# A change to a kernel

A Trainium2 kernel in raw Bass. Each change is traced through the code before it is run; then its result is given, and at the end why.

## The inputs

From the reference program:

~~~python
kernel_name = 'mk_vit_tower_cls_d2_tok_img1024_r4_274b4b'
~~~

The reference program's inputs, by name, type and shape:

~~~text
x: float32 [64, 3, 64, 64]
cls_tok: float32 [1, 1, 256]
L0_tok_W: float32 [768, 256]
L0_attn_Wr: float32 [256, 256]
L0_attn_Wk: float32 [256, 256]
L0_attn_Wv: float32 [256, 256]
L0_attn_Wo: float32 [256, 256]
L0_attn_r_mu: float32 [256]
L0_attn_k_mu: float32 [256]
L0_attn_v_mu: float32 [256]
L0_attn_w: float32 [256]
L0_attn_u: float32 [256]
L0_ffn_gate_w: float32 [1024, 256]
L0_ffn_up_w: float32 [1024, 256]
L0_ffn_down_w: float32 [256, 1024]
L0_ffn_s_in: float32 [1]
L0_ffn_s_in_down: float32 [1]
L1_attn_Wq: float32 [256, 1024]
L1_attn_Wk: float32 [256, 1024]
L1_attn_Wv: float32 [256, 1024]
L1_attn_Wo: float32 [1024, 256]
L1_attn_bo: float32 [256]
L1_ffn_gate_w: float32 [64, 256]
L1_ffn_gate_b: float32 [64]
L1_ffn_w1: float32 [64, 176, 256]
L1_ffn_w2: float32 [64, 256, 176]
L1_ffn_w3: float32 [64, 176, 256]
L1_ffn_ws1: float32 [352, 256]
L1_ffn_ws2: float32 [256, 352]
L1_ffn_ws3: float32 [352, 256]
~~~

## The kernel

This version passes the check below. Parts that the changes do not touch are left out, as marked.

~~~python
from contextlib import ExitStack
import concourse.bass as bass
from concourse import mybir
F32 = mybir.dt.float32
BF16 = mybir.dt.bfloat16
F32R = mybir.dt.float32r
I32 = mybir.dt.int32
U32 = mybir.dt.uint32
ALU = mybir.AluOpType
ACT = mybir.ActivationFunctionType
AX = mybir.AxisListType
RMAX = bass.bass_isa.ReduceOp.max
P = 128
B, T, D = 64, 17, 256
N = B * T
NT = -(-N // P)
DC = D // P
CH = 4
CW = N // CH
CB = B // CH
PF = 768 // P
I0 = 1024
IC = I0 // P
BLK = 16
NBW = 2048 // BLK
NHB = I0 // BLK
E_MAGIC = 2.0 ** 20
Q_MAGIC = 2.0 ** 22
Q_FLOOR = Q_MAGIC * (1.0 + 2.0 ** -7)
# ... lines 30 to 33 left out
GT = 16
GW = 4 * T
SLOT = 32
# ... lines 37 to 42 left out
def rows(t):
    return min(P, N - t * P)
def bc(ap, axis, n):
    a = ap.unsqueeze(axis)
    shape = list(a.shape)
    shape[axis] = n
    return a.broadcast_to(shape)
# ... lines 50 to 69 left out
    def cut(self, shape, dt=F32):
        n = 1
        for x in shape[1:]:
            n *= x
        words = n if dt != BF16 else -(-n // 2)
        a = self.tile[0:shape[0], self.at:self.at + words]
        self.at += words
        assert self.at <= self.words, (self.at, self.words)
        if dt != F32:
            a = a.bitcast(dt)[:, 0:n]
        if len(shape) == 3:
            a = a.rearrange("p (a b) -> p a b", a=shape[1])
        if len(shape) == 4:
            a = a.rearrange("p (a b c) -> p a b c", a=shape[1], b=shape[2])
        return a
def build(nc, A, out):
    with ExitStack() as ctx:
# ... lines 87 to 92 left out
        ps = ctx.enter_context(nc.psum_tensor("ps", [P, 8, 512], F32))
# ... lines 94 to 97 left out
        ident_bf = sb("ident_bf", [P, P], BF16)
        stats = sb("stats", [P, NT, 6])
        mv = sb("mv", [P, NT, 2])
# ... lines 101 to 105 left out
        wT = [sb("wgT", [P, DC, I0], BF16), sb("wuT", [P, DC, I0], BF16), sb("wdT", [P, IC, D], BF16)]
        gsc = sb("gsc", [P, 5])
        gs6 = sb("gs6", [P, 5])
        gin = sb("gin", [P, 5])
        gil = sb("gil", [P, 5])
        alp = sb("alp", [P, 3])
# ... lines 112 to 115 left out
        before = sb("before", [P, P], BF16)
# ... lines 117 to 121 left out
        reg1 = Region(early.enter_context(nc.sbuf_tensor("region1", [P, R1W], F32)), R1W)
# ... lines 123 to 127 left out
        wraw = [reg1.cut([P, 2048]) for _ in range(3)]
# ... lines 129 to 131 left out
        wsc = reg1.cut([P, 3, NBW])
        wscm = reg1.cut([P, NBW], BF16)
        wscb = reg1.cut([P, NBW], BF16)
        R2W = 28000
        reg2 = Region(early.enter_context(nc.sbuf_tensor("region2", [P, R2W], F32)), R2W)
# ... lines 137 to 146 left out
        mix = [reg2.cut([P, DC, N]) for _ in range(3)]
# ... lines 148 to 154 left out
        sA = [reg2.cut([P, N]) for _ in range(2)]
        sB = [reg2.cut([P, N]) for _ in range(2)]
        reg2.restart()
        xsc = reg2.cut([P, 3, 3 * D])
        xam = reg2.cut([P, NT, D // BLK])
        xss = reg2.cut([P, 3, NT, D // BLK])
        xsm = reg2.cut([P, NT, D // BLK], BF16)
        xsb = reg2.cut([P, NT, D // BLK], BF16)
# ... lines 163 to 176 stand in the diff
        vT = reg2.cut([P, B, SLOT])
        vp = [reg2.cut([P, GT, P]) for _ in range(2)]
        sc = reg2.cut([P, 2 * GT, SLOT])
        prT = reg2.cut([P, 2 * GT, SLOT])
        pbd = [reg2.cut([P, 2 * GT, GW]) for _ in range(2)]
        attnT = reg2.cut([P, HP, N])
# ... lines 183 to 187 left out
        wpair = [reg1.cut([P, 3, DC, P]) for _ in range(2)]
# ... lines 189 to 191 left out
        shared_w = [reg1.cut([P, DC, SI]) for _ in range(2)]
# ... lines 193 to 198 left out
        w13 = [reg1.cut([P, DC, 2 * EI]) for _ in range(4)]
        w2 = [reg1.cut([EH, 2, D]) for _ in range(4)]
# ... lines 201 to 218 left out
        shg = [reg2.cut([P, CW]) for _ in range(3)]
        shu = [reg2.cut([P, CW]) for _ in range(3)]
        onehot = [reg2.cut([P, CAP, NT], BF16) for _ in range(2)]
        cols = [reg2.cut([P, NT, 5], BF16) for _ in range(2)]
        slw = [reg2.cut([P, 1]) for _ in range(4)]
        slf = [reg2.cut([P, 1]) for _ in range(4)]
        sld = [reg2.cut([P, 1]).bitcast(U32) for _ in range(4)]
        sli = [reg2.cut([P, 1]).bitcast(U32) for _ in range(4)]
        xb = [reg2.cut([P, D]) for _ in range(4)]
        es = [reg2.cut([P, EI]) for _ in range(2)]
# ... lines 229 to 281 left out
        ln_tr, ln_nT = ({k: sem(f"{x}{k}") for k in (0, 2, 3)} for x in ("ln_tr", "ln_nT"))
# ... lines 283 to 294 left out
        s_wdiv = sem("s_wdiv")
# ... lines 296 to 298 left out
        s_hdiv = sem("s_hdiv")
        s_habs = sem("s_habs")
# ... lines 301 to 306 left out
        s_wq = sem("s_wq")
        s_alp = sem("s_alp")
        s_wtr = sem("s_wtr")
        s_wT = sem("s_wT")
# ... lines 311 to 313 left out
        s_gu = sem("s_gu")
        s_gate = sem("s_gate")
        s_hid = sem("s_hid")
        s_hq = sem("s_hq")
        s_htr = sem("s_htr")
        s_hqT = sem("s_hqT")
        s_down = sem("s_down")
        s_h2 = sem("s_h2")
# ... lines 322 to 394 left out
        LN_PARTS = [(0, 6), (6, NT)]
        RKV = [(1, 0), (2, 0), (1, 1), (2, 1), (0, 0), (0, 1)]
        MIXED = {1: 2, 2: 4, 0: 6}
        wqb = [wq4, wq4b, wq4]
        groups = [(0, 2), (2, 4), (4, 6), (6, 8), (8, 9)]
        @block.sync
        def _(sp):
# ... lines 402 to 423 left out
            sp.wait_ge(s_wT, 6)
# ... lines 425 to 443 left out
            for t in range(NT):
                sp.wait_ge(ln_xn[3], t + 1)
                sp.dma_start(x_rows[t * P:t * P + rows(t), :], xn[0:rows(t), t, :]).then_inc(s_xrow, 16)
# ... lines 447 to 477 left out
        def _(pool):
# ... lines 479 to 481 left out
            nc.gpsimd.memset(mv[:, :, :], 1.0).then_inc(s_const, 1)
# ... lines 483 to 487 left out
            nc.gpsimd.tensor_copy(ident_bf[:, :], ident[:, :]).then_inc(s_ident, 1)
# ... lines 489 to 493 left out
            def ln(k, part):
                a, b = LN_PARTS[part]
                pool.wait_ge(ln_pow, 2 * k + part + 1)
# ... lines 497 to 517 left out
            pool.wait_ge(s_down, NT)
# ... lines 519 to 521 left out
            nc.gpsimd.memset(sc[:, :, T:SLOT], 0.0).then_inc(s_zero, 1)
# ... lines 523 to 526 left out
            nc.gpsimd.tensor_tensor(h[:, :, :], h[:, :, :], bc(bo, 1, NT), ALU.add).then_inc(s_hbo, 1)
# ... lines 528 to 559 left out
            def add(e, m):
# ... lines 561 to 566 left out
                nc.gpsimd.indirect_dma_start(
                    out=y_rows[m % 2], out_offset=bass.IndirectOffsetOnAxis(ap=sld[m], axis=0), in_=yb[m], in_offset=None,
                    bounds_check=last_row, oob_is_err=False, compute_op=ALU.add).then_inc(s_add[m % 2], 16)
            def pool_step(n, m):
                if not isinstance(n, int) or 0 <= n + 3 < E:
                    gather(n + 3, (m + 3) % 4)
                if not isinstance(n, int) or 0 <= n - 2 < E:
                    add(n - 2, (m - 2) % 4)
# ... lines 575 to 577 left out
        def _(pe):
            def ln(k, lo=0, hi=len(groups)):
                pe.wait_ge(s_ident, 2)
                for g in range(lo, hi):
                    a, b = groups[g]
                    pe.wait_ge(ln_xn[k], b)
                    if g >= 2:
                        pe.wait_ge(ln_nT[k] if k < 2 else ln_low[k], g - 1)
                    for t in range(a, b):
                        for c in range(DC):
                            last = nc.tensor.transpose(
                                ps[:, g % 2, c * 256 + (t - a) * P:c * 256 + (t - a) * P + rows(t)],
                                xn[0:rows(t), t, c * P:(c + 1) * P], ident[0:rows(t), 0:rows(t)])
# ... lines 591 to 598 left out
            for t in range(NT):
                if t % 3 == 0:
                    pe.wait_ge(s_patch[t // 3], 16)
                if t >= 8:
                    pe.wait_ge(s_h0, t - 7)
                for c in range(PF):
                    nc.tensor.matmul(ps[0:rows(t), t % 8, 0:D], patch[:, c, t * P:t * P + rows(t)], tokw[:, c, :],
                                     start=(c == 0), stop=False)
                nc.tensor.matmul(ps[0:rows(t), t % 8, 0:D], clsm[:, t * P:t * P + rows(t)], clsr,
# ... lines 608 to 613 stand in the diff
                if o == 0:
                    pe.wait_ge(s_mix, MIXED[s])
                for q in range(CH):
                    b = 2 + n % 6
                    if n >= 6:
                        pe.wait_ge(s_rkv_ev, n - 5)
                    for c in range(DC):
                        mm = nc.tensor.matmul(ps[:, b, 0:CW], rw[:, s, c * D + o * P:c * D + (o + 1) * P],
# ... lines 622 to 640 stand in the diff
                if t < 6:
                    pe.wait_ge(s_rkv_ev, 24)
                else:
                    pe.wait_ge(s_h1, t - 5)
                for c in range(DC):
                    mm = nc.tensor.matmul(ps[0:rows(t), 2 + t % 6, 0:D], vv[:, c, t * P:t * P + rows(t)],
                                          rw[:, 3, c * D:(c + 1) * D], start=(c == 0), stop=(c == DC - 1))
                mm.then_inc(s_wo0, 1)
            def transpose_tokens(g):
                pe.wait_ge(s_xq, g + 1)
                pe.wait_ge(s_wT, 6 if g == 2 else 4)
                bank = ps[:, min(g, 1), :].bitcast(BF16)
                for c in range(DC):
                    for t in range(3 * g, 3 * g + 3):
                        at = c * 3 * P + (t - 3 * g) * P
                        mm = nc.tensor.transpose(bank[:, at:at + rows(t)], xq[0:rows(t), t, c * P:(c + 1) * P],
                                                 ident_bf[0:rows(t), 0:rows(t)])
                mm.then_inc(s_xtr, 1)
            transpose_tokens(0)
            for n in range(NT + 3):
                if n < NT:
# ... lines 662 to 665 left out
                    for m in range(2):
                        if t >= 1:
                            pe.wait_ge((s_gate, s_hid)[m], t)
                        for j in range(2):
                            for c in range(DC):
                                mm = nc.tensor.matmul(ps[0:rows(t), 2 + 2 * m + j, :], xqT[:, c, t * P:t * P + rows(t)],
                                                      wT[m][:, c, j * 512:(j + 1) * 512], start=(c == 0), stop=(c == 1))
                        mm.then_inc(s_gu, 1)
# ... lines 674 to 678 left out
                if n >= 3:
                    t = n - 3
                    pe.wait_ge(s_hq, t + 1)
                    if t >= 1:
                        pe.wait_ge(s_hqT, t)
                    if t == 0:
                        pe.wait_ge(s_wT, 6)
                    bank = ps[:, 6, :].bitcast(BF16)
                    for j in range(IC):
                        mm = nc.tensor.transpose(bank[:, j * P:j * P + rows(t)], hq[t % 4][0:rows(t), j * P:(j + 1) * P],
                                                 ident_bf[0:rows(t), 0:rows(t)])
                    mm.then_inc(s_htr, 1)
                    pe.wait_ge(s_hqT, t + 1)
                    if t >= 2:
                        pe.wait_ge(s_h2, t - 1)
# ... lines 694 to 697 left out
                    mm.then_inc(s_down, 1)
            pe.wait_ge(s_h2, NT)
# ... lines 700 to 751 left out
            pe.wait_ge(ln_low[2], len(groups))
# ... lines 753 to 773 left out
            for q in range(CH):
# ... lines 775 to 779 left out
                if q == 2:
                    ln(3, 3)
                    pe.wait_ge(ln_low[3], len(groups))
# ... lines 783 to 865 left out
            for t in range(NT):
                pe.wait_ge(s_sh_ev, 24) if t < 4 else pe.wait_ge(s_h4, t - 3)
                for ic, (a, b) in enumerate(SIC):
                    mm = nc.tensor.matmul(ps[0:rows(t), t % 4, 0:D], hsh[0:b - a, ic, t * P:t * P + rows(t)],
# ... lines 870 to 874 left out
        def _(act):
            def norm(k, part):
                act.wait_ge(ln_scale, 2 * k + part + 1)
                for t in range(*LN_PARTS[part]):
                    r = slice(0, rows(t))
                    nc.scalar.activation(xn[r, t, :], h[r, t, :], ACT.Identity, scale=rstd[r, t:t + 1],
                                         bias=shift[r, t:t + 1]).then_inc(ln_xn[k], 1)
            def ln(k, lo=0, hi=len(groups)):
                for g in range(lo, hi):
                    a, b = groups[g]
                    act.wait_ge(ln_tr[k], g + 1)
                    w = (b - 1 - a) * P + rows(b - 1)
                    nc.scalar.activation((nT if k < 2 else nTh)[:, :, a * P:a * P + w],
                                         ps[:, g % 2, :].rearrange("p (c n) -> p c n", c=DC)[:, :, 0:w],
                                         ACT.Copy).then_inc(ln_nT[k], 1)
            def weight_size(m):
                act.wait_ge(s_wdiv, m + 1)
                if m == 2:
                    act.wait_ge(s_wtr, 2)
                nc.scalar.activation(wqb[m], wraw[m], ACT.Abs, scale=Q_MAGIC).then_inc(s_wabs, 1)
            for t in range(NT):
                act.wait_ge(s_tokmm, t + 1)
# ... lines 897 to 908 stand in the diff
            for s in (1, 2, 0):
                for c in range(DC):
                    nc.scalar.activation(mix[s][:, c, :].rearrange("p (b t) -> p b t", t=T)[:, :, 1:T],
                                         nT[:, c, :].rearrange("p (b t) -> p b t", t=T)[:, :, 0:T - 1],
                                         ACT.Copy, scale=omu[:, s, c:c + 1]).then_inc(s_shift, 1)
            act.wait_ge(s_rw, 16 * 5)
# ... lines 915 to 920 stand in the diff
                for j in range(2):
                    nc.scalar.activation(d0[:, 2 * o + j, :], msk.rearrange("p b t -> p (b t)"), ACT.Copy,
                                         scale=edec[:, j, o:o + 1]).then_inc(s_d0, 1)
            act.wait_ge(s_yzero, 16)
            act.wait_ge(s_scanz, 1)
            n = 0
            for s, o in RKV:
                for q in range(CH):
                    act.wait_ge(s_rkv, n + 1)
                    src = ps[:, 2 + n % 6, 0:CW]
                    cs = slice(q * CW, (q + 1) * CW)
                    if s == 0:
                        nc.scalar.activation(sig[:, o, cs], src, ACT.Sigmoid).then_inc(s_rkv_ev, 1)
                    elif s == 1:
                        nc.scalar.activation(ekk[:, o, cs], src, ACT.Exp)
                        nc.scalar.activation(
                            dB[:, o, cs].rearrange("p (b t) -> p b t", t=T)[:, :, 2:T],
                            src.rearrange("p (b t) -> p b t", t=T)[:, :, 1:T - 1],
                            ACT.Exp, scale=-1.0).then_inc(s_rkv_ev, 1)
# ... lines 940 to 957 stand in the diff
                act.wait_ge(s_xtr, g + 1)
                w = 2 * P + rows(3 * g + 2)
                nc.scalar.activation(xqT[:, :, g * 3 * P:g * 3 * P + w],
                                     ps[:, min(g, 1), :].bitcast(BF16)[:, 0:6 * P].rearrange(
                                         "p (c n) -> p c n", c=DC)[:, :, 0:w], ACT.Copy).then_inc(s_xqT, 1)
            def token_size(g):
                act.wait_ge(s_xdiv, g + 1)
                nc.scalar.activation(xq[:, 3 * g:3 * g + 3, :].rearrange("p t n -> p (t n)"), xsc[:, g, :], ACT.Abs,
                                     scale=Q_MAGIC).then_inc(s_xabs, 1)
            def hidden_size(t):
# ... lines 968 to 974 stand in the diff
            act.wait_ge(s_alp, 1)
            for n in range(NT + 3):
                if n < NT:
                    r = slice(0, rows(n))
                    act.wait_ge(s_gu, 2 * n + 1)
                    if n >= 2:
                        act.wait_ge(s_hid, n - 1)
                    nc.scalar.activation(gate[n % 2][r, :], ps[r, 2:4, :].rearrange("p a b -> p (a b)"),
                                         ACT.Silu, scale=alp[r, 0:1]).then_inc(s_gate, 1)
# ... lines 984 to 987 left out
                if n == 2:
                    move_weight(2)
                if n >= 3:
                    t = n - 3
                    act.wait_ge(s_htr, t + 1)
                    if t >= 2:
                        act.wait_ge(s_down, t - 1)
                    nc.scalar.activation(hqT[t % 2][:, :, 0:rows(t)],
                                         ps[:, 6, :].bitcast(BF16).rearrange("p (j n) -> p j n", j=IC)[:, :, 0:rows(t)],
                                         ACT.Copy).then_inc(s_hqT, 1)
            norm(2, 0)
            norm(2, 1)
            ln(2)
            def high_part(n, j):
                act.wait_ge(s_wpair[j], 16 * (n // 2 + 1) if isinstance(n, int) else (n - j) * 8 + 16)
                nc.scalar.activation(wpair_h[j], wpair[j], ACT.Copy).then_inc(s_whi, 1)
            def move(n, j):
                first = 0 if isinstance(n, int) and n == 0 else 4 * HPF * n - 8
                if not (isinstance(n, int) and n == HP):
                    for k in range(12):
                        act.wait_ge(s_fill, first + k + 1)
                        q = k % 4
                        src = ps[:, q, 0:CW]
                        if k // 4 == 0:
                            nc.scalar.activation(qT[:, CB * q:CB * (q + 1), 0:T], src.rearrange("p (b t) -> p b t", t=T),
                                                 ACT.Copy, scale=0.125).then_inc(s_evac, 1)
                        elif k // 4 == 1:
                            for hd in range(2):
                                f = slice(DH * hd, DH * hd + DH)
                                ins = nc.scalar.activation(kbd[f, 4 * q:4 * q + 4, hd, :],
                                                           ps[f, q, 0:CW].rearrange("p (g w) -> p g w", w=GW), ACT.Copy)
                            ins.then_inc(s_evac, 1)
                        else:
                            nc.scalar.activation(vT[:, CB * q:CB * (q + 1), 0:T], src.rearrange("p (b t) -> p b t", t=T),
                                                 ACT.Copy).then_inc(s_evac, 1)
                    for g in range(4):
                        act.wait_ge(s_fill, first + 13 + g)
                        nc.scalar.activation(vp[j][:, 4 * g:4 * g + 4, :].rearrange("p a b -> p (a b)"), ps[:, g, :],
                                             ACT.Copy).then_inc(s_evac, 1)
# ... lines 1027 to 1039 left out
                if not (isinstance(n, int) and n == HP):
                    act.wait_ge(s_sub, n + 1)
                    nc.scalar.activation(sc[:, :, 0:T], sc[:, :, 0:T], ACT.Exp).then_inc(s_exp, 1)
            act.wait_ge(s_zero, 3)
            high_part(0, 0)
            for n in range(HP + 1):
                if n + 1 < HP:
                    high_part(n + 1, (n + 1) % 2)
                if n == HP:
# ... lines 1049 to 1051 left out
                    nc.scalar.activation(gate_h, gate_w, ACT.Copy).then_inc(s_shi, 1)
# ... lines 1053 to 1056 left out
            for q in range(CH):
# ... lines 1058 to 1060 left out
                nc.scalar.activation(lgT[:, q * CW:(q + 1) * CW], ps[0:E, 6 + q % 2, 0:CW], ACT.Copy).then_inc(s_lgT, 1)
# ... lines 1062 to 1072 left out
            def act_step(n, m):
                known = isinstance(n, int)
                if not known or 0 <= n + 4 < E:
                    e, k = n + 4, m
                    need(act, s_slots, e - 1)
                    src = prob3[:, e, :, :] if known else prob3[:, bass.ds(e, 1), :, :].rearrange("p e t k -> p (e t) k")
                    nc.scalar.activation(cols[k % 2][:, :, 2:5], src, ACT.Copy).then_inc(s_cols, 1)
                if not known or 0 <= n + 1 < E:
# ... lines 1081 to 1083 left out
                    nc.scalar.activation(xbT_h[k % 2], ps[:, k % 2, 0:2 * P].rearrange("p (c n) -> p c n", c=DC),
                                         ACT.Copy).then_inc(s_xbT, 1)
                    act.wait_ge(s_w13[k], 4 * (e - k) + 16)
                    nc.scalar.activation(w13_h[k % 2], w13[k], ACT.Copy).then_inc(s_w1h, 1)
                if not known or 0 <= n - 1 < E:
# ... lines 1089 to 1091 left out
                    nc.scalar.activation(ehT[k % 2], ps[0:EH, 4, 0:2 * P].rearrange("p (c n) -> p c n", c=2),
                                         ACT.Copy).then_inc(s_ehT, 1)
# ... lines 1094 to 1097 left out
                if not known or 0 <= n - 2 < E:
# ... lines 1099 to 1101 left out
                    nc.scalar.activation(yb[k], ps[:, 5 + 2 * (k % 2), 0:D], ACT.Copy).then_inc(s_yb, 1)
# ... lines 1103 to 1105 left out
        def _(dve):
            chain = [0]
            def link(ins):
                chain[0] += 1
                ins.then_inc(s_dve, 1)
                dve.wait_ge(s_dve, chain[0])
            V = nc.vector
            def ln_stats(t):
                link(V.bn_stats(stats[0:rows(t), t, :], h[0:rows(t), t, :]))
                V.bn_aggr(mv[0:rows(t), t, :], stats[0:rows(t), t, :])
            def mark(ins):
                chain[0] += 1
                ins.then_inc(s_dve, 1)
                return chain[0]
            def after(count):
                dve.wait_ge(s_dve, count)
            def ln_norm(k, part):
                ln_variance(k, part)
                ln_finish(k, part)
            def ln_variance(k, part):
                a, b = LN_PARTS[part]
                link(V.memset(nwt[0:1, 0:1], 0.0))
                V.tensor_scalar(veps[:, a:b], mv[:, a:b, 1], EPS, None, ALU.add).then_inc(ln_pow, 1)
            def ln_finish(k, part):
                a, b = LN_PARTS[part]
                dve.wait_ge(ln_powed, 2 * k + part + 1)
                link(V.tensor_tensor(nwt[:, a:b], rstd[:, a:b], rstd[:, a:b], ALU.mult))
                link(V.tensor_tensor(nwt[:, a:b], nwt[:, a:b], veps[:, a:b], ALU.mult))
                link(V.tensor_scalar(nwt[:, a:b], nwt[:, a:b], -0.5, 1.5, ALU.mult, ALU.add))
                link(V.tensor_tensor(rstd[:, a:b], rstd[:, a:b], nwt[:, a:b], ALU.mult))
                V.scalar_tensor_tensor(out=shift[:, a:b], in0=mv[:, a:b, 0], scalar=-1.0, in1=rstd[:, a:b],
                                       op0=ALU.mult, op1=ALU.mult).then_inc(ln_scale, 1)
            def block_scales(am, sc, low, scb, g):
# ... lines 1139 to 1156 stand in the diff
                link(V.tensor_reduce(am, weight_blocks(wraw[m], m), AX.X, ALU.max, apply_absolute_value=True))
                V.tensor_reduce(wmx[:, m:m + 1], wam[:, m, :], AX.X, ALU.max).then_inc(s_wmx, 1)
            def weight_scales(m):
                dve.wait_ge(s_wmxa, m + 1)
                link(V.reciprocal(gsc[:, m:m + 1], wmx_all[:, m:m + 1]))
# ... lines 1162 to 1183 stand in the diff
            for part, (a, b) in enumerate(LN_PARTS):
                for t in range(a, b):
                    dve.wait_ge(s_h0, t + 1)
                    ln_stats(t)
# ... lines 1188 to 1196 stand in the diff
            dve.wait_ge(s_tokmm, NT)
            for s in range(3):
                V.memset(mix[s].rearrange("p c (b t) -> p (c b) t", t=T)[:, :, 0:1], 0.0).then_inc(s_mixz, 1)
# ... lines 1200 to 1205 stand in the diff
                    dve.wait_ge(s_shift, 2 * i + c + 1)
# ... lines 1207 to 1214 stand in the diff
                dve.wait_ge(s_rkv_ev, (2 * o + 1) * CH)
                done_b = mark(V.tensor_tensor_scan(sB[o], d0[:, 2 * o + 1, :], dB[:, o, :], 0.0, ALU.mult, ALU.add))
                dve.wait_ge(s_rkv_ev, (2 * o + 2) * CH)
                done_a = mark(V.tensor_tensor(dA[:, o, :, 2:T], by_t(ekk[:, o, :])[:, :, 1:T - 1],
                                              by_t(vv[:, o, :])[:, :, 1:T - 1], ALU.mult))
                after(done_b)
                done_b = mark(V.tensor_tensor(sB[o], sB[o], vv[:, o, :], ALU.mult))
                after(done_a)
                done_a = mark(V.tensor_tensor_scan(sA[o], d0[:, 2 * o, :], dA[:, o, :, :].rearrange("p b t -> p (b t)"), 0.0,
                                                   ALU.mult, ALU.add))
                after(done_b)
                link(V.tensor_tensor(by_t(sB[o]), by_t(sB[o]), bc(cnt, 1, B), ALU.add))
                link(V.scalar_tensor_tensor(out=sB[o], in0=sB[o], scalar=eu[:, o:o + 1], in1=ekk[:, o, :],
# ... lines 1228 to 1238 stand in the diff
                f = lambda a: a[:, t, :].rearrange("p t b -> p (t b)")
                x = xn[:, t, :].rearrange("p t (b k) -> p (t b) k", k=BLK)
                dve.wait_ge(ln_xn[1], 3 * g + 3)
                link(V.tensor_reduce(f(xam), x, AX.X, ALU.max, apply_absolute_value=True))
                link(block_scales(f(xam), [f(xss[:, i]) for i in range(3)], f(xsm), f(xsb), 3))
                V.tensor_tensor(xsc[:, g, :].rearrange("p (b k) -> p b k", k=BLK), x, bc(f(xss[:, 2]), 2, BLK),
                                ALU.mult).then_inc(s_xdiv, 1)
            def round_tokens(g):
                t = slice(3 * g, 3 * g + 3)
# ... lines 1248 to 1250 left out
                q = q.rearrange("p (b k) -> p b k", k=BLK)
                V.tensor_tensor(q, q, bc(xsb[:, t, :].rearrange("p t b -> p (t b)"), 2, BLK), ALU.mult).then_inc(s_xq, 1)
            for part, (a, b) in enumerate(LN_PARTS):
                for t in range(a, b):
                    dve.wait_ge(s_wo0, t + 1)
                    V.tensor_tensor(h[0:rows(t), t, :], ps[0:rows(t), 2 + t % 6, 0:D], h[0:rows(t), t, :],
                                    ALU.add).then_inc(s_h1, 1)
                    dve.wait_ge(s_h1, t + 1)
                    ln_stats(t)
                if part == 0:
                    ln_norm(1, 0)
            ln_variance(1, 1)
            token_scales(0)
            ln_finish(1, 1)
            token_scales(1)
            round_tokens(0)
# ... lines 1267 to 1335 stand in the diff
                for g in range(lo, hi):
                    a, b = groups[g]
                    dve.wait_ge(ln_nT[k], g + 1)
                    w = (b - 1 - a) * P + rows(b - 1)
                    V.tensor_tensor(nTl[:, :, a * P:a * P + w],
                                    ps[:, g % 2, :].rearrange("p (c n) -> p c n", c=DC)[:, :, 0:w],
                                    nTh[:, :, a * P:a * P + w].bitcast(F32), ALU.subtract).then_inc(ln_low[k], 1)
            def low_part(n, j):
                dve.wait_ge(s_whi, n + 1)
                V.tensor_tensor(wpair_l[j], wpair[j], wpair_h[j].bitcast(F32), ALU.subtract).then_inc(s_wlo, 1)
            def softmax(n, j):
                for half in range(2):
                    dve.wait_ge(s_qk, 2 * n + half + 1)
                    for hd in range(2):
                        bias = alibi[:, 2 * n + hd, :] if isinstance(n, int) else \
                            alibi[:, bass.ds(2 * n + hd, 1), :].rearrange("p a b -> p (a b)")
                        for q in range(4):
                            r = slice(SLOT * q, SLOT * q + SLOT)
                            s0 = GT * hd + 8 * half
                            last = V.tensor_tensor(
                                sc[r, s0:s0 + 8, 0:T].rearrange("p (a b) t -> p a b t", a=4),
                                ps[r, 4:8, 0:4 * GW].rearrange("p a (b h t) -> p a b h t", b=2, h=2)[
                                    :, :, :, hd, q * T:(q + 1) * T],
                                bc(bc(bias[r, :], 1, 2), 1, 4), ALU.add)
                    last.then_inc(s_ext, 1)
                dve.wait_ge(s_ext, 2 * n + 2)
                s = sc[:, :, 0:T]
                V.tensor_reduce(smx, s, AX.X, ALU.max).then_inc(s_att, 1)
                dve.wait_ge(s_att, 5 * n + 1)
                V.tensor_tensor(s, s, bc(smx, 2, T), ALU.subtract).then_inc(s_sub, 1)
                dve.wait_ge(s_exp, n + 1)
                V.tensor_reduce(ssum, s, AX.X, ALU.add).then_inc(s_att, 1)
                dve.wait_ge(s_att, 5 * n + 2)
                V.reciprocal(ssum, ssum).then_inc(s_att, 1)
                dve.wait_ge(s_att, 5 * n + 3)
                V.tensor_tensor(s, s, bc(ssum, 2, T), ALU.mult).then_inc(s_att, 1)
                dve.wait_ge(s_att, 5 * n + 4)
                need(dve, s_spread, 4 * n)
                V.transpose(prT.rearrange("p a b -> p (a b)"), sc.rearrange("p a b -> p (a b)")).then_inc(s_prT, 1)
                dve.wait_ge(s_prT, n + 1)
                V.engine_nop().then_inc(s_att, 1)
            low_parts(2, 0, len(groups))
# ... lines 1378 to 1385 left out
            for k in range(2):
                V.tensor_tensor(shared_l[k], shared_w[k], shared_h[k].bitcast(F32), ALU.subtract)
            V.tensor_tensor(gate_l, gate_w, gate_h.bitcast(F32), ALU.subtract).then_inc(s_slo, 1)
            dve.wait_ge(s_hbo, 1)
            for part, (a, b) in enumerate(LN_PARTS):
                for t in range(a, b):
                    dve.wait_ge(s_proj, t + 1)
                    V.tensor_tensor(h[0:rows(t), t, :], ps[0:rows(t), 4 + t % 4, 0:D], h[0:rows(t), t, :],
                                    ALU.add).then_inc(s_h3, 1)
# ... lines 1395 to 1406 left out
            V.tensor_tensor(lg, lg, bc(gmx, 2, E), ALU.subtract).then_inc(s_glg, 1)
# ... lines 1408 to 1440 left out
            def dve_step(n, m):
                known = isinstance(n, int)
                if not known or 0 <= n + 3 < E:
                    e, k = n + 3, (m + 3) % 4
                    dve.wait_ge(s_slots, e + 1)
                    V.tensor_reduce(slf[k], ps[:, 6, 0:2], AX.X, ALU.add).then_inc(s_slf, 1)
                    need(dve, s_eh, e - 3)
                    V.tensor_reduce(slw[k], ps[:, 6, 2:5], AX.X, ALU.add).then_inc(s_sldec, 1)
                    dve.wait_ge(s_slf, e + 1)
                    V.tensor_scalar(sli[k], slf[k], float(SKIP), None, ALU.add).then_inc(s_id, 1)
                if not known or 0 <= n + 4 < E:
# ... lines 1452 to 1454 left out
                    V.tensor_tensor(onehot[k % 2], slot1[:, :, :], bc(row, 1, CAP), ALU.is_equal).then_inc(s_oneh, 1)
                if not known or 0 <= n + 1 < E:
# ... lines 1457 to 1459 left out
                    V.tensor_tensor(xbT_l[k % 2], ps[:, k % 2, 0:2 * P].rearrange("p (c n) -> p c n", c=DC),
                                    xbT_h[k % 2].bitcast(F32), ALU.subtract).then_inc(s_xbl, 1)
                    dve.wait_ge(s_w1h, e + 1)
                    V.tensor_tensor(w13_l[k], w13[k], w13_h[k % 2].bitcast(F32), ALU.subtract).then_inc(s_w1l, 1)
# ... lines 1464 to 1472 left out
            for t in range(NT):
                dve.wait_ge(s_z, t + 1)
                V.tensor_tensor(h[0:rows(t), t, :], ps[0:rows(t), t % 4, 0:D], h[0:rows(t), t, :],
                                ALU.add).then_inc(s_h4, 1)
# ... lines 1477 to 1530 left out
~~~

## The check

Each version is built for the chip and then run in the instruction-level simulator with its race detector on. The run must end, and the outputs must be finite and agree with the reference within bounds. A version can fail by a data race, a semaphore race, a deadlock, NaN or inf, wrong values, a read of memory that it has not written, or a refusal by the build. The simulator fills memory that was never written with NaN and refuses most reads of bytes that still belong to an earlier tile.

## Change 1, to the kernel above

~~~diff
--- before.py
+++ after.py
@@ -163,14 +163,13 @@
         xq = reg2.cut([P, NT, D], BF16)
         xqT = reg2.cut([P, DC, N], BF16)
         gate = [reg2.cut([P, I0]) for _ in range(2)]
-        hid = [reg2.cut([P, I0]) for _ in range(3)]
+        hid = [reg2.cut([P, I0]) for _ in range(4)]
         hq = [reg2.cut([P, I0], BF16) for _ in range(4)]
         hqT = [reg2.cut([P, IC, P], BF16) for _ in range(2)]
-        ham = [reg2.cut([P, NHB]) for _ in range(2)]
-        hss = [reg2.cut([P, 3, NHB]) for _ in range(2)]
-        hsm = [reg2.cut([P, NHB], BF16) for _ in range(2)]
-        hsb = [reg2.cut([P, NHB], BF16) for _ in range(2)]
-        hneg = [reg2.cut([P, NHB], BF16) for _ in range(2)]
+        ham = [reg2.cut([P, 2, NHB]) for _ in range(2)]
+        hss = [reg2.cut([P, 3, 2 * NHB]) for _ in range(2)]
+        hsm = [reg2.cut([P, 2 * NHB], BF16) for _ in range(2)]
+        hsb = [reg2.cut([P, 2 * NHB], BF16) for _ in range(2)]
         reg2.restart()
         qT = reg2.cut([P, B, SLOT])
         kbd = reg2.cut([P, GT, 2, GW])
@@ -608,6 +607,20 @@
                                  start=False, stop=True).then_inc(s_tokmm, 1)
             pe.wait_ge(s_h0, NT)
             ln(0)
+            def transpose_weight(m):
+                pe.wait_ge(s_wq, m + 1)
+                for c in range(2):
+                    k = 2 * m + c
+                    if k >= 2:
+                        pe.wait_ge(s_wT, k - 1)
+                    bank = ps[:, k % 2, :].bitcast(BF16)
+                    for j in range(8):
+                        src = wqb[m][:, j * D + c * P:j * D + (c + 1) * P] if m < 2 else \
+                            wqb[m][:, c * I0 + j * P:c * I0 + (j + 1) * P]
+                        mm = nc.tensor.transpose(bank[:, j * P:(j + 1) * P], src, ident_bf[:, :])
+                    mm.then_inc(s_wtr, 1)
+            pe.wait_ge(ln_nT[0], len(groups))
+            transpose_weight(0)
             pe.wait_ge(s_rw, 16 * 5)
             n = 0
             for s, o in RKV:
@@ -622,19 +635,6 @@
                                               mix[s][:, c, q * CW:(q + 1) * CW], start=(c == 0), stop=(c == DC - 1))
                     mm.then_inc(s_rkv, 1)
                     n += 1
-            def transpose_weight(m):
-                pe.wait_ge(s_wq, m + 1)
-                for c in range(2):
-                    k = 2 * m + c
-                    if k >= 2:
-                        pe.wait_ge(s_wT, k - 1)
-                    bank = ps[:, k % 2, :].bitcast(BF16)
-                    for j in range(8):
-                        src = wqb[m][:, j * D + c * P:j * D + (c + 1) * P] if m < 2 else \
-                            wqb[m][:, c * I0 + j * P:c * I0 + (j + 1) * P]
-                        mm = nc.tensor.transpose(bank[:, j * P:(j + 1) * P], src, ident_bf[:, :])
-                    mm.then_inc(s_wtr, 1)
-            transpose_weight(0)
             transpose_weight(1)
             pe.wait_ge(s_y0, 2)
             for t in range(NT):
@@ -897,12 +897,11 @@
                 nc.scalar.activation(h[0:rows(t), t, :], ps[0:rows(t), t % 8, 0:D], ACT.Copy).then_inc(s_h0, 1)
                 if t == 3:
                     weight_size(0)
-                if t == 6:
-                    norm(0, 0)
+            norm(0, 0)
             ln(0, 0, 3)
+            weight_size(1)
             norm(0, 1)
             ln(0, 3)
-            weight_size(1)
             act.wait_ge(ln_nT[0], len(groups))
             act.wait_ge(s_omu, 1)
             act.wait_ge(s_mixz, 3)
@@ -915,6 +914,16 @@
             nc.scalar.activation(edec[:, 0, :], rvec[:, 3, :], ACT.Exp, scale=-1.0).then_inc(s_edec, 1)
             nc.scalar.activation(edec[:, 1, :], rvec[:, 3, :], ACT.Exp).then_inc(s_edec, 1)
             nc.scalar.activation(eu, rvec[:, 4, :], ACT.Exp).then_inc(s_edec, 1)
+            def move_weight(m):
+                for k in (2 * m, 2 * m + 1):
+                    act.wait_ge(s_wtr, k + 1)
+                    bank = ps[:, k % 2, :].bitcast(BF16)
+                    if m < 2:
+                        nc.scalar.activation(wT[m][:, k % 2, :], bank, ACT.Copy).then_inc(s_wT, 1)
+                    else:
+                        nc.scalar.activation(wT[2][:, :, (k % 2) * P:(k % 2 + 1) * P],
+                                             bank.rearrange("p (j n) -> p j n", j=IC), ACT.Copy).then_inc(s_wT, 1)
+            move_weight(0)
             act.wait_ge(s_edec, 3)
             act.wait_ge(s_msk, 4)
             for o in range(DC):
@@ -940,18 +949,8 @@
                     else:
                         nc.scalar.activation(vv[:, o, cs], src, ACT.Copy).then_inc(s_rkv_ev, 1)
                     n += 1
-            def move_weight(m):
-                for k in (2 * m, 2 * m + 1):
-                    act.wait_ge(s_wtr, k + 1)
-                    bank = ps[:, k % 2, :].bitcast(BF16)
-                    if m < 2:
-                        nc.scalar.activation(wT[m][:, k % 2, :], bank, ACT.Copy).then_inc(s_wT, 1)
-                    else:
-                        nc.scalar.activation(wT[2][:, :, (k % 2) * P:(k % 2 + 1) * P],
-                                             bank.rearrange("p (j n) -> p j n", j=IC), ACT.Copy).then_inc(s_wT, 1)
-            move_weight(0)
+            weight_size(2)
             move_weight(1)
-            weight_size(2)
             norm(1, 0)
             norm(1, 1)
             def move_tokens(g):
@@ -968,7 +967,7 @@
                 act.wait_ge(s_hdiv, t + 1)
                 if t >= 4:
                     act.wait_ge(s_htr, t - 3)
-                nc.scalar.activation(hq[t % 4], hid[t % 3], ACT.Abs, scale=Q_MAGIC).then_inc(s_habs, 1)
+                nc.scalar.activation(hq[t % 4], hid[t % 4], ACT.Abs, scale=Q_MAGIC).then_inc(s_habs, 1)
             for g in range(3):
                 token_size(g)
             move_tokens(0)
@@ -1139,18 +1138,21 @@
                 link(V.tensor_scalar(sc[0], am, gs6[:, g:g + 1], 448.0, ALU.mult, ALU.min))
                 link(V.tensor_scalar(low, sc[0], 2.0 ** -6, None, ALU.max))
                 link(V.scalar_tensor_tensor(out=sc[1], in0=low, scalar=E_MAGIC, in1=sc[0], op0=ALU.mult, op1=ALU.add))
-                link(V.scalar_tensor_tensor(out=scb, in0=low, scalar=-E_MAGIC, in1=sc[1], op0=ALU.mult, op1=ALU.add))
+                link(V.scalar_tensor_tensor(out=scb, in0=low, scalar=E_MAGIC, in1=sc[1], op0=ALU.mult, op1=ALU.subtract))
                 link(V.tensor_scalar(sc[2], scb, gil[:, g:g + 1], 1e-24, ALU.mult, ALU.max))
-                link(V.reciprocal(sc[2], sc[2]))
-                return V.tensor_scalar(scb, scb, -1.0, None, ALU.mult)
+                return V.reciprocal(sc[2], sc[2])
             def round_fp4(x, q):
                 link(V.scalar_tensor_tensor(out=x, in0=q, scalar=Q_FLOOR, in1=x, op0=ALU.max, op1=ALU.add))
                 link(V.scalar_tensor_tensor(out=q, in0=q, scalar=Q_FLOOR, in1=x, op0=ALU.max, op1=ALU.subtract))
                 link(V.tensor_scalar(q, q, 6.0, -6.0, ALU.min, ALU.max))
             def weight_blocks(x, m):
                 return x.rearrange("p (j k b) -> p j b k", j=2, k=BLK) if m == 2 else x.rearrange("p (b k) -> p b k", k=BLK)
-            def weight_spread(x, m):
-                return bc(x.rearrange("p (j b) -> p j b", j=2), 3, BLK) if m == 2 else bc(x, 2, BLK)
+            def weight_divide(x, scale, m):
+                if m == 2:
+                    x = x.rearrange("p (j k b) -> p j k b", j=2, k=BLK)
+                    return V.tensor_tensor(x, x, bc(scale.rearrange("p (j b) -> p j b", j=2), 2, BLK), ALU.mult)
+                x = x.rearrange("p (b k) -> p b k", k=BLK)
+                return V.tensor_tensor(x, x, bc(scale, 2, BLK), ALU.mult)
             def weight_maxima(m):
                 dve.wait_ge(s_qw[m], 16)
                 am = wam[:, m, :].rearrange("p (j b) -> p j b", j=2) if m == 2 else wam[:, m, :]
@@ -1162,22 +1164,20 @@
                 link(V.tensor_scalar(gsc[:, m:m + 1], gsc[:, m:m + 1], 448.0 * 6.0, None, ALU.mult))
                 link(V.tensor_scalar(gs6[:, m:m + 1], gsc[:, m:m + 1], 1.0 / 6.0, None, ALU.mult))
                 link(V.reciprocal(gin[:, m:m + 1], gsc[:, m:m + 1]))
-                link(V.tensor_scalar(gil[:, m:m + 1], gin[:, m:m + 1], 1.0 - 2.0 ** -23, None, ALU.mult))
+                link(V.tensor_scalar(gil[:, m:m + 1], gin[:, m:m + 1], -(1.0 - 2.0 ** -23), None, ALU.mult))
                 link(block_scales(wam[:, m, :], [wsc[:, i, :] for i in range(3)], wscm, wscb, m))
-                x = weight_blocks(wraw[m], m)
-                V.tensor_tensor(x, x, weight_spread(wsc[:, 2, :], m), ALU.mult).then_inc(s_wdiv, 1)
+                weight_divide(wraw[m], wsc[:, 2, :], m).then_inc(s_wdiv, 1)
             def round_weight(m):
                 dve.wait_ge(s_wabs, m + 1)
                 round_fp4(wraw[m], wqb[m])
-                q = weight_blocks(wqb[m], m)
-                V.tensor_tensor(q, q, weight_spread(wscb, m), ALU.mult).then_inc(s_wq, 1)
+                weight_divide(wqb[m], wscb, m).then_inc(s_wq, 1)
             dve.wait_ge(s_const, 4)
             V.memset(zeros, 0.0).then_inc(s_zeros, 1)
             V.memset(xn[:, NT - 1, :], 0.0)
             V.memset(h[64:128, NT - 1, :], 0.0)
             dve.wait_ge(s_gs, 16)
             link(V.reciprocal(gin[:, 3:5], gsc[:, 3:5]))
-            link(V.tensor_scalar(gil[:, 3:5], gin[:, 3:5], 1.0 - 2.0 ** -23, None, ALU.mult))
+            link(V.tensor_scalar(gil[:, 3:5], gin[:, 3:5], -(1.0 - 2.0 ** -23), None, ALU.mult))
             link(V.tensor_scalar(gs6[:, 3:5], gsc[:, 3:5], 1.0 / 6.0, None, ALU.mult))
             weight_maxima(0)
             weight_scales(0)
@@ -1188,9 +1188,10 @@
                     if t == 2:
                         weight_maxima(1)
                         round_weight(0)
-                    if t == 5:
-                        weight_scales(1)
                 ln_norm(0, part)
+                if part == 0:
+                    weight_scales(1)
+            weight_maxima(2)
             dve.wait_ge(s_rw, 16 * 5)
             link(V.tensor_scalar(omu, rvec[:, 0:3, :], -1.0, 1.0, ALU.mult, ALU.add))
             V.engine_nop().then_inc(s_omu, 1)
@@ -1200,6 +1201,7 @@
             link(V.memset(dA.rearrange("p c b t -> p (c b) t")[:, :, 0:2], 0.0))
             dve.wait_ge(s_yzero, 16)
             V.memset(dB.rearrange("p c (b t) -> p (c b) t", t=T)[:, :, 0:2], 0.0).then_inc(s_scanz, 1)
+            round_weight(1)
             dve.wait_ge(s_mixz, 3)
             for i, s in enumerate((1, 2, 0)):
                 for c in range(DC):
@@ -1207,8 +1209,7 @@
                     V.scalar_tensor_tensor(out=mix[s][:, c, :], in0=nT[:, c, :], scalar=rvec[:, s, c:c + 1],
                                            in1=mix[s][:, c, :], op0=ALU.mult, op1=ALU.add).then_inc(s_mix, 1)
             dve.wait_ge(s_msk, 4)
-            round_weight(1)
-            weight_maxima(2)
+            weight_scales(2)
             by_t = lambda a: a.rearrange("p (b t) -> p b t", t=T)
             for o in range(DC):
                 dve.wait_ge(s_d0, 4)
@@ -1228,11 +1229,12 @@
                                             op0=ALU.mult, op1=ALU.mult))
                 after(done_a)
                 link(V.tensor_tensor(sA[o], sA[o], sB[o], ALU.add))
-            weight_scales(2)
             for o in range(DC):
                 dve.wait_ge(s_rkv_ev, (5 + o) * CH)
                 V.tensor_tensor(vv[:, o, :], sA[o], sig[:, o, :], ALU.mult).then_inc(s_y0, 1)
+            round_weight(2)
             link(V.tensor_tensor(alp[:, 0:1], gin[:, 3:4], gin[:, 0:1], ALU.mult))
+            link(V.tensor_tensor(alp[:, 2:3], gin[:, 4:5], gin[:, 2:3], ALU.mult))
             V.tensor_tensor(alp[:, 1:2], gin[:, 3:4], gin[:, 1:2], ALU.mult).then_inc(s_alp, 1)
             def token_scales(g):
                 t = slice(3 * g, 3 * g + 3)
@@ -1267,69 +1269,91 @@
             token_scales(2)
             round_tokens(1)
             round_tokens(2)
-            round_weight(2)
-            link(V.tensor_tensor(alp[:, 2:3], gin[:, 4:5], gin[:, 2:3], ALU.mult))
-            for n in range(NT + 5):
-                scales, rounding, adding = n < NT, 0 <= n - 1 < NT, 0 <= n - 4 < NT
-                if scales:
-                    am, (a0, a1, a2) = ham[n % 2], [hss[n % 2][:, i, :] for i in range(3)]
-                    low, sb8, v, r = hsm[n % 2], hsb[n % 2], hid[n % 3], slice(0, rows(n))
-                    dve.wait_ge(s_gate, n + 1)
-                    dve.wait_ge(s_gu, 2 * n + 2)
-                    V.scalar_tensor_tensor(out=v[r, :], in0=ps[r, 4:6, :].rearrange("p a b -> p (a b)"), scalar=alp[r, 1:2],
-                                           in1=gate[n % 2][r, :], op0=ALU.mult, op1=ALU.mult).then_inc(s_hid, 1)
-                if adding:
-                    t = n - 4
-                    u = slice(0, rows(t))
-                    dve.wait_ge(s_down, t + 1)
-                    V.scalar_tensor_tensor(out=h[u, t, :], in0=ps[u, 7 if t % 2 else 0, 0:D], scalar=alp[u, 2:3],
-                                           in1=h[u, t, :], op0=ALU.mult, op1=ALU.add).then_inc(s_h2, 1)
-                if scales:
-                    dve.wait_ge(s_hid, n + 1)
-                    done_s = mark(V.tensor_reduce(am, v.rearrange("p (k b) -> p b k", k=BLK), AX.X, ALU.max,
-                                                  apply_absolute_value=True))
-                if adding:
-                    dve.wait_ge(s_h2, t + 1)
-                    done_a = mark(V.bn_stats(stats[u, t, :], h[u, t, :]))
-                if rounding:
-                    w = n - 1
-                    x, q = hid[w % 3], hq[w % 4]
-                    dve.wait_ge(s_habs, w + 1)
+            def hidden(t):
+                r = slice(0, rows(t))
+                dve.wait_ge(s_gate, t + 1)
+                dve.wait_ge(s_gu, 2 * t + 2)
+                V.scalar_tensor_tensor(out=hid[t % 4][r, :], in0=ps[r, 4:6, :].rearrange("p a b -> p (a b)"),
+                                       scalar=alp[r, 1:2], in1=gate[t % 2][r, :], op0=ALU.mult,
+                                       op1=ALU.mult).then_inc(s_hid, 1)
+                dve.wait_ge(s_hid, t + 1)
+            def hidden_maxima(t, am):
+                link(V.tensor_reduce(am, hid[t % 4].rearrange("p (k b) -> p b k", k=BLK), AX.X, ALU.max,
+                                     apply_absolute_value=True))
+            def divide_hidden(t, inv):
+                v = hid[t % 4].rearrange("p (k b) -> p k b", k=BLK)
+                V.tensor_tensor(v, v, bc(inv, 1, BLK), ALU.mult).then_inc(s_hdiv, 1)
+            def scale_hidden(t, neg):
+                q = hq[t % 4].rearrange("p (k b) -> p k b", k=BLK)
+                V.tensor_tensor(q, q, bc(neg, 1, BLK), ALU.mult).then_inc(s_hq, 1)
+            def add_down(t):
+                u = slice(0, rows(t))
+                dve.wait_ge(s_down, t + 1)
+                V.scalar_tensor_tensor(out=h[u, t, :], in0=ps[u, 7 if t % 2 else 0, 0:D], scalar=alp[u, 2:3],
+                                       in1=h[u, t, :], op0=ALU.mult, op1=ALU.add).then_inc(s_h2, 1)
+                dve.wait_ge(s_h2, t + 1)
+                ln_stats(t)
+            for n in range(0, NT + 5, 2):
+                fresh = [t for t in (n, n + 1) if t < NT]
+                old = [t for t in (n - 2, n - 1) if 0 <= t < NT]
+                i = n // 2 % 2
+                a0, a1, a2 = (hss[i][:, j, 0:NHB * len(fresh)] for j in range(3))
+                low, neg = (x[i][:, 0:NHB * len(fresh)] for x in (hsm, hsb))
+                for t in fresh:
+                    hidden(t)
+                    hidden_maxima(t, ham[i][:, t - n, :])
+                    if 0 <= t - 5 < NT:
+                        add_down(t - 5)
+                if not fresh:
+                    for t in range(4 if n == 10 else 7, 7 if n == 10 else NT):
+                        add_down(t)
+                if fresh:
+                    done_s = mark(V.tensor_scalar(a0, ham[i].rearrange("p a b -> p (a b)")[:, 0:NHB * len(fresh)],
+                                                  gs6[:, 4:5], 448.0, ALU.mult, ALU.min))
+                for t in old[0:1]:
+                    x, q = hid[t % 4], hq[t % 4]
+                    dve.wait_ge(s_habs, t + 1)
                     done_r = mark(V.scalar_tensor_tensor(out=x, in0=q, scalar=Q_FLOOR, in1=x, op0=ALU.max, op1=ALU.add))
-                if scales:
-                    after(done_s)
-                    done_s = mark(V.tensor_scalar(a0, am, gs6[:, 4:5], 448.0, ALU.mult, ALU.min))
-                if adding:
-                    after(done_a)
-                    V.bn_aggr(mv[u, t, :], stats[u, t, :])
-                if scales:
+                if fresh:
                     after(done_s)
                     done_s = mark(V.tensor_scalar(low, a0, 2.0 ** -6, None, ALU.max))
-                if rounding:
+                for t in old[0:1]:
                     after(done_r)
                     done_r = mark(V.scalar_tensor_tensor(out=q, in0=q, scalar=Q_FLOOR, in1=x, op0=ALU.max, op1=ALU.subtract))
-                if scales:
+                if fresh:
                     after(done_s)
                     done_s = mark(V.scalar_tensor_tensor(out=a1, in0=low, scalar=E_MAGIC, in1=a0, op0=ALU.mult, op1=ALU.add))
-                if rounding:
+                for t in old[0:1]:
                     after(done_r)
                     done_r = mark(V.tensor_scalar(q, q, 6.0, -6.0, ALU.min, ALU.max))
-                if scales:
+                if fresh:
                     after(done_s)
-                    done_s = mark(V.scalar_tensor_tensor(out=sb8, in0=low, scalar=-E_MAGIC, in1=a1, op0=ALU.mult, op1=ALU.add))
-                if rounding:
+                    done_s = mark(V.scalar_tensor_tensor(out=neg, in0=low, scalar=E_MAGIC, in1=a1, op0=ALU.mult,
+                                                         op1=ALU.subtract))
+                for t in old[0:1]:
                     after(done_r)
-                    q = q.rearrange("p (k b) -> p k b", k=BLK)
-                    V.tensor_tensor(q, q, bc(hneg[w % 2], 1, BLK), ALU.mult).then_inc(s_hq, 1)
-                if scales:
+                    scale_hidden(t, hsb[1 - i][:, 0:NHB])
+                if fresh:
                     after(done_s)
-                    done_s = mark(V.tensor_scalar(a2, sb8, gil[:, 4:5], 1e-24, ALU.mult, ALU.max))
-                    done_n = mark(V.tensor_scalar(hneg[n % 2], sb8, -1.0, None, ALU.mult))
+                    done_s = mark(V.tensor_scalar(a2, neg, gil[:, 4:5], 1e-24, ALU.mult, ALU.max))
+                for t in old[1:2]:
+                    x, q = hid[t % 4], hq[t % 4]
+                    dve.wait_ge(s_habs, t + 1)
+                    done_r = mark(V.scalar_tensor_tensor(out=x, in0=q, scalar=Q_FLOOR, in1=x, op0=ALU.max, op1=ALU.add))
+                if fresh:
                     after(done_s)
-                    link(V.reciprocal(a2, a2))
-                    v = v.rearrange("p (k b) -> p k b", k=BLK)
-                    V.tensor_tensor(v, v, bc(a2, 1, BLK), ALU.mult).then_inc(s_hdiv, 1)
-                if n - 4 == LN_PARTS[0][1]:
+                    done_s = mark(V.reciprocal(a2, a2))
+                for t in old[1:2]:
+                    after(done_r)
+                    done_r = mark(V.scalar_tensor_tensor(out=q, in0=q, scalar=Q_FLOOR, in1=x, op0=ALU.max, op1=ALU.subtract))
+                for t in fresh:
+                    after(done_s)
+                    divide_hidden(t, a2[:, NHB * (t - n):NHB * (t - n + 1)])
+                for t in old[1:2]:
+                    after(done_r)
+                    link(V.tensor_scalar(q, q, 6.0, -6.0, ALU.min, ALU.max))
+                    scale_hidden(t, hsb[1 - i][:, NHB:2 * NHB])
+                if n == 10:
                     ln_norm(2, 0)
             ln_norm(2, 1)
             def low_parts(k, lo, hi):
~~~

### Trace

1. The hunks in order.
- Buffers: `hid` 3→4. `ham`, `hss`, `hsm`, `hsb` double in width. `hneg` goes.
- PE: `transpose_weight(0)` (banks 0,1; `s_wq`, `s_wtr`, `s_wT`) moves before RKV.
- ACT: `norm(0,0)` moves after the token loop, and `weight_size(1)` between `ln(0,0,3)` and `norm(0,1)`. `move_weight(0)` moves before `d0`, and `weight_size(2)` before `move_weight(1)`. `hidden_size` reads `hid[t % 4]`.
- DVE scales: `scb` is produced negative, `gil` is negative, and the reciprocal comes last. `weight_divide` replaces the spread.
- DVE order: `weight_scales(1)`, `weight_maxima(2)`, `round_weight(1)`, `weight_scales(2)`, `round_weight(2)` and `alp[:,2:3]` move.
- DVE hidden loop: rewritten in pairs.

2. Space, in words of region2 after its restart: 2304+144+432+72+72+1152+1088+2048+4096+2048+1024+256+768+128+128 = 15760, under `R2W = 28000`. The region allows it if `restart` returns to the start. Its body is left out.
Could the larger overlay hit live data? `mix`, `sA`, `sB` and the scan buffers are dead by `hidden(0)`, since all `s_h1` additions come earlier. The next overlay's `sc` memset follows `pool.wait_ge(s_down, NT)`, which comes after every hidden tile has been rounded and multiplied. Closed for the printed accesses.

3. Signs. `low*E_MAGIC - sc[1]` is minus the rounded scale. Times the negative `gil` it is positive, so `max 1e-24` and the reciprocal are as before. The old code negated `scb` at the end, so its final value is the same. `round_fp4` leaves a negated value, and the negative scale restores it. `alp` uses `gin`, whose sign is unchanged. All of gil 0..2 and 3:5 carry the new sign. Values agree.

4. `weight_divide`, m=2: 2048 = 2·16·64. Scale [P,128] becomes [P,2,64], then [P,2,16,64] by `bc(...,2,BLK)`. Maxima used `p j b k` over the same layout, so the block (j,b) matches. For m<2 the form is [P,128,16] as before. All operands are SBUF on VectorE, with at most three free dims.

5. Banks 0,1 for `transpose_weight(0)`. Could ACT still be reading LN data there? `pe.wait_ge(ln_nT[0], len(groups))` closes that. RKV uses banks 2..7. `transpose_weight(1)` has k=2,3 and waits `s_wT` 1 and 2, given by `move_weight(0)`, now earlier on ACT.

6. Start-up cycle test. ACT issues all nine `s_h0` copies, then `norm(0,0)` waits `ln_scale` 1. DVE gets h0 1..6, does `round_weight(0)` at t=2 (needs `s_wabs` 1, issued after ACT's t=3), then `ln_norm(0,0)`, then `weight_scales(1)`. ACT's `weight_size(1)` needs `s_wdiv` 2. DVE reaches it without anything from `norm(0,1)`. DVE part 1 needs only h0 7..9 from ACT. PE's group 3 needs `ln_xn` 8 from `norm(0,1)`, after `weight_size(1)`, so there is no circle.
`round_weight(1)` needs `s_wabs` 2, which ACT gives before it needs `s_mixz`.

7. Shared `wscb`, `wsc`: `round_weight(0)` precedes `weight_scales(1)`, and `round_weight(1)` precedes `weight_scales(2)`. `wq4` is reused for m=2: `weight_size` has `act.wait_ge(s_wtr, 2)`. PE signals this before RKV, so `weight_size(2)` can go first. `round_weight(2)` waits `s_wabs` 3, issued right after the RKV evacuations. From ACT, DVE's `s_y0` depends on nothing later than those evacuations. Then PE's `transpose_weight(1)` runs, and `s_y0` is already given by DVE without it.
Pool's order for `s_wmxa` is left out. The earlier maxima only come sooner. The old DVE already demanded `s_wmxa` 2 before `ln_norm(0,0)` and 3 before LN 1. `weight_scales(2)` now stands before the scans, so a Pool step needing a scan result first would block. No printed line shows one.

8. Pair loop, n=0: fresh 0,1, no old. `hidden(0)`, maxima into `ham[0][:,0]`, `hidden(1)`. The latter needs ACT's gate(1) before ACT blocks on `s_hdiv` 1. Where `hidden_size` is called is left out. A call for tile n-1 in step n runs, while a call for tile n in step n would block. This stays unresolved.

9. Middle, n=4: fresh 4,5, old 2,3. `hidden(4)` writes `hid[0]`. Tile 0 was rounded in trip n=2. Gu(4) follows PE step 3, with transposition of tile 0 (`s_hq` 1, given) and down of tile 0. `hidden(5)` needs gu(5), after PE step 4: tile 1, `s_hq` 2, given in trip 2, with no `s_h2` wait. Then `add_down(0)` waits `s_down` 1, given.
For n=6: `hidden(6)`; `add_down(1)`; `hidden(7)` needs PE step 6: tile 3, `s_h2` ≥ 2, tiles 0 and 1. Both are added. The addition stands before `hidden(7)`, so this closes exactly. `add_down(2)` needs `s_down` 3, from PE step 5.

10. Last trips. n=8: fresh [8], old [6,7]. `hidden(8)` needs PE step 7: tile 4, `s_h2` ≥ 3, tiles 0..2, added. `add_down(3)` follows.
n=10: additions 4,5,6. Down(6) needs `s_hq` 7 and `s_h2` ≥ 5, where tile 4 is added first. Tile 8 rounds with `hsb[0]`; at n=8 i=0, and at n=10 1-i=0. `ln_norm(2,0)` has stats 0..5. Even a Pool waiting for `s_down` 9 is served: `s_hq` 9 is given and `s_h2` is 7.
n=12: additions 7,8. Down(8) waited `s_h2` ≥ 7. All nine are counted.

11. Same-engine hazards in the pair. The scale chain uses `after(done_s)` before each dependent read. `x, q` for old[0] finish before old[1] rebinds them. `done_r` is waited before each step. Both `divide_hidden` calls follow `after(done_s)` on the reciprocal. hid slots n, n+1, n-2, n-1 mod 4 are distinct. `hsb[i]` is rewritten two trips later, with many `s_dve` waits between.

12. Uninitialised reads? Tile 8 has 64 rows, and `hidden_maxima` reads 128 partitions of `hid[0]`. Partitions 64..127 hold tile 4's finite values. `hid[3]` is filled by tile 3. `ham` is sliced to NHB at n=8, so its second half is not read. No NaN arises.

13. At n=10 and 12 the views `hss[i][:, j, 0:0]` are empty and are used by no instruction. Whether slicing to nothing is refused is unknown builder behaviour.

14. Weighing. No printed line yields a fault. The riskiest new access is `hidden(n+1)` before `hdiv(n)`, with PE's `s_h2` wait behind it; `add_down(t - 5)` inside the fresh loop closes that wait. What stays open is the left-out call of `hidden_size` and Pool's order. The forecast is a pass, with a deadlock the next likeliest end.

Verdict before the run: it passes the check (chance of passing: 79 in 100).

### Result

The version passed the check. It also gave the right result on a Trainium2 chip.

## Why change 1 passed

A near version deadlocked:

~~~text
DeadlockException: Deadlock detected!
simulate(): machine quiescent with 41 timeline(s) still parked — deadlock:
  core 0 I-1050: parked on SemWait { wait: SyncWait { sync_type: semaphore, id: 166, ant_name: Some("s_h2"), wait_mode: sem_ge_imm, wait_value: Some(6), wait_reg: None }, receive_overhead_ns: 29 }
  core 0 I-266: parked on SemWait { wait: SyncWait { sync_type: semaphore, id: 116, ant_name: Some("ln_pow"), wait_mode: sem_ge_imm, wait_value: Some(5), wait_reg: None }, receive_overhead_ns: 35 }
[cut]
~~~

From that version to this one:

~~~diff
--- before.py
+++ after.py
@@ -1306,5 +1306,5 @@
                         add_down(t - 5)
                 if not fresh:
-                    for t in range(n - 5, min(n - 3, NT)):
+                    for t in range(4 if n == 10 else 7, 7 if n == 10 else NT):
                         add_down(t)
                 if fresh:
~~~

The easiest break is the count in `s_h2`. `add_down(t)` increments it once, then waits `dve.wait_ge(s_h2, t + 1)`, so every tile must be added once and in order. The paired loop reaches tiles 0 to 3 through `add_down(t - 5)`, because `t` stops at 8. The line `for t in range(4 if n == 10 else 7, 7 if n == 10 else NT):` adds 4, 5, 6 at n=10 and 7, 8 at n=12.

The near version had `range(n - 5, min(n - 3, NT))`: 5, 6 at n=10 and 7, 8 at n=12. Tile 4 was never added. `add_down(5)` raises `s_h2` from 4 to 5, then waits for 6. Only the Vector engine increments it, so it blocks itself. PE's wait before the down product of tile 7 is also for 6 and would stick too. I-1050 is likely one of these two; the message names no engine.

The message's `ln_pow` wait for 5 fits Pool's `2 * k + part + 1` with k=2, part 0: `ln_norm(2, 0)`, which stands after the blocked additions. The rule comes from the code: a wait for `t + 1` needs `t + 1` earlier increments. The run on the chip also gave the right result.

The trace in hindsight. The forecast was right. Step 10 decided it: it lists additions 4, 5, 6 and then 7, 8, nine in all, and notes that tile 4 is added before the down product of tile 6 needs `s_h2` 5. Step 9 covers earlier additions, among them 0 before `hidden(6)` and 1 before `hidden(7)`. Step 10 does not mention the Vector engine's own wait for `t + 1` inside `add_down`, where the near version blocks. Steps 2, 7 and 8 left the body of `restart`, Pool's order and the place where `hidden_size` is called open, and step 13 left the empty slices open; the pass shows that none of these blocks the run or is refused.

To carry over. When a loop is regrouped into pairs, list which tiles each branch handles, tail trips included, and check that each is handled once and in order wherever a wait counts `t + 1` increments.
